# A change to a kernel

A Trainium2 kernel in raw Bass for eight cores. Each change is traced through the code before it is run; then its result is given, and at the end why.

## The inputs

The reference program's inputs, by name, type and shape, before any split over the cores:

~~~text
L0_attn_x: float32 [8, 256, 256]
L0_attn_wq: float32 [256, 2048]
L0_attn_wk: float32 [256, 2048]
L0_attn_wv: float32 [256, 2048]
L0_attn_conv_q: float32 [4, 2048]
L0_attn_conv_k: float32 [4, 2048]
L0_attn_conv_v: float32 [4, 2048]
L0_attn_wfa: float32 [256, 128]
L0_attn_wfb: float32 [128, 16]
L0_attn_wb: float32 [256, 16]
L0_attn_wga: float32 [256, 128]
L0_attn_wgb: float32 [128, 2048]
L0_attn_a_log: float32 [16]
L0_attn_dt_bias: float32 [16]
L0_attn_o_norm_w: float32 [128]
L0_attn_wo: float32 [2048, 256]
L0_attn_ln1_w: float32 [256]
L0_attn_ln2_w: float32 [256]
L0_attn_w_gate: float32 [256, 1024]
L0_attn_w_up: float32 [256, 1024]
L0_attn_w_down: float32 [1024, 256]
L0_ffn_router_w: float32 [256, 8]
L0_ffn_Wa: float32 [8, 256, 128]
L0_ffn_Wb: float32 [8, 128, 256]
~~~

## The kernel

This version passes the check below. Parts that the changes do not touch are left out, as marked.

~~~python
from contextlib import ExitStack
import concourse.bass as bass
from concourse import mybir
F32 = mybir.dt.float32
F32R = mybir.dt.float32r
U32 = mybir.dt.uint32
ALU = mybir.AluOpType
ACT = mybir.ActivationFunctionType
AX = mybir.AxisListType
LOG_EXP = "natural_log_exp_and_others"
SILU = "silu_and_others"
CORES = 8
P = 128
T, D = 256, 256
KT = D // P
TT_ = T // P
# ... lines 17 to 23 left out
PER = 2
UNITS = H // PER
CH = PER * TT_
N = CH * P
WSLOTS = 4
OSLOTS = 2
# ... lines 30 to 43 left out
YSLOTS = 4
# ... lines 45 to 47 left out
def wait(eng, sem, value):
    if value > 0:
        eng.wait_ge(sem, value)
# ... lines 51 to 71 left out
    def wait(self, eng):
        eng.wait_ge(self.sem, self.count)
# ... lines 74 to 87 left out
def allocate(nc, ctx):
# ... lines 89 to 147 left out
    g.ident = sb("ident", [P, P])
    g.ident_r = sb("ident_r", [P, P], F32R)
    g.upto = sb("upto", [P, P])
    g.after = sb("after", [P, P])
# ... lines 152 to 156 left out
    g.onorm = sb("onorm", [P, 1])
# ... lines 158 to 160 left out
    g.gT = room[:].rearrange("p (u n) -> p u n", u=UNITS)
    g.router = sb("router", [P, KT, NE])
    room = sb("projections_or_mlp", [P, WSLOTS * 3 * KT * PER * DH])
# ... lines 164 to 167 left out
    g.wgb = sb("wgb", [LOW, WSLOTS, PER * DH])
    g.wo = sb("wo", [P, OSLOTS, PER, D])
# ... lines 170 to 201 left out
    g.Kd = sb("Kd", [P, UNITS, PER, DH])
# ... lines 203 to 207 left out
    g.Y = [sb(f"Y{i}", [P, CH, P]) for i in range(YSLOTS)]
    g.flat = [sb(f"flat{i}", [P, SUBS, SUB]) for i in range(YSLOTS)]
# ... lines 210 to 214 left out
    g.St = sb("St", [P, PER, DH])
    g.QS = sb("QS", [P, CH, DH])
    g.O = by_chunk(g.conv[2][:])
    g.OG = g.xnT[:].rearrange("p k t -> p (k t)")
    g.og_parts = [rounded("og_hi", "experts_or_gates", 0, [P, UNITS, N]), rounded("og_lo", "Pt", 0, [P, UNITS, N])]
    g.wo_hi = rounded("wo_hi", "qT", 0, [P, UNITS, PER, D])
    g.wo_lo = rounded("wo_lo", "wo", 0, [P, OSLOTS, PER, D])
# ... lines 222 to 238 left out
    g.bank = [ctx.enter_context(nc.psum_tensor(f"bank{i}", [P, N], F32)) for i in range(8)]
# ... lines 240 to 272 left out
def norm_vector(nc, dve, g, S, n, x):
    stats_vector(nc, dve, g, S, n, x, "f", g.f_stats, g.f_mv)
    dve.wait_ge(S("rstd"), n + 1)
    for t in range(TT_):
        nc.vector.tensor_scalar(g.xn[:, t, :], x[:, t, :], g.f_mv[:, t, 0:1], g.rstd[:, t:t + 1], ALU.subtract,
                                ALU.mult).then_inc(S("xn"), 1)
    nc.vector.tensor_tensor(g.q1[:], g.f_mv[:, :, 1], g.rstd[:], ALU.mult).then_inc(*g.v.next())
    g.v.wait(dve)
    nc.vector.tensor_tensor(g.q2[:], g.q1[:], g.rstd[:], ALU.mult).then_inc(*g.v.next())
    g.v.wait(dve)
    nc.vector.tensor_scalar(g.q3[:], g.q2[:], float(D), 1e-24, ALU.mult, ALU.max).then_inc(S("q3"), 1)
def router_vector(nc, dve, g, S, n):
# ... lines 285 to 293 left out
    nc.vector.tensor_tensor(g.diff[:], g.logits[:], g.top[:, :, 0:1].to_broadcast([P, TT_, NE]), ALU.subtract
# ... lines 295 to 300 left out
    nc.vector.tensor_tensor(g.diff2[:], g.diff[:], spread(g.rn[:, :], [P, TT_, NE]), ALU.mult
# ... lines 302 to 314 left out
    nc.vector.tensor_tensor(g.chosen[:], g.ex[:], g.hits[:], ALU.mult).then_inc(*g.v.next())
# ... lines 316 to 320 left out
    nc.vector.scalar_tensor_tensor(out=g.comb[:], in0=g.chosen[:], scalar=0.5,
                                   in1=spread(g.rtotal[:, :], [P, TT_, NE]), op0=ALU.mult, op1=ALU.mult
                                   ).then_inc(*g.v.next())
    g.v.wait(dve)
def weigh(nc, dve, g, S, n, e, x, out):
    dve.wait_ge(S("down"), n * NE + e + 1)
    for t in range(TT_):
        if e > 0:
            dve.wait_ge(S("weighed"), (n * NE + e - 1) * TT_ + t + 1)
        nc.vector.scalar_tensor_tensor(
            out=out[:, t, :], in0=down_bank(g, n, e)[:, t * D:(t + 1) * D], scalar=g.comb[:, t, e:e + 1],
            in1=(x if e == 0 else out)[:, t, :], op0=ALU.mult, op1=ALU.add).then_inc(S("weighed"), 1)
# ... lines 333 to 341 left out
def second_vector(nc, dve, g, S):
    norm_vector(nc, dve, g, S, 1, g.x2)
    dve.wait_ge(S("xn_hi"), 2)
    nc.vector.tensor_tensor(g.xn_parts[1], g.bank[0][:].rearrange("p (k t) -> p k t", k=KT),
                            g.xn_parts[0].bitcast(F32), ALU.subtract).then_inc(S("xn_lo"), 1)
# ... lines 347 to 369 left out
def first_scalar(nc, act, g, S):
    def hidden(p):
        act.wait_ge(S("up"), p + 1)
        nc.scalar.activation(g.first_hidden[p], g.bank[2 + p % 2][:], ACT.Copy).then_inc(S("hc"), 1)
    norm_scalar(nc, act, g, S, 0)
    act.wait_ge(S("xT"), 1)
    nc.scalar.activation(g.xnT[:, 0, :], g.bank[XT_BANKS[0]][:, 0:T], ACT.Copy).then_inc(S("xn_hi"), 1)
# ... lines 377 to 381 left out
def second_scalar(nc, act, g, S):
    norm_scalar(nc, act, g, S, 1)
    act.wait_ge(S("xT"), KT + 1)
    nc.scalar.activation(g.xn_parts[0].rearrange("p k t -> p (k t)"), g.bank[0][:], ACT.Copy).then_inc(S("xn_hi"), 1)
    length_scalar(nc, act, g, S, 1)
    def hidden(p):
        act.wait_ge(S("up"), PAIRS + p + 1)
        wait(act, S("hc_lo"), p - 1)
        nc.scalar.activation(g.hc[p % 2][:], g.bank[2 + p % 2][:], ACT.Copy)
        nc.scalar.activation(g.hidden[p][0], g.bank[2 + p % 2][:], ACT.Copy).then_inc(S("hc"), 1)
# ... lines 392 to 402 left out
def first_tensor(nc, pe, g, S):
    for k in range(KT):
        for t in range(TT_):
            pe.wait_ge(S("xn"), t + 1)
            last = nc.tensor.transpose(g.bank[XT_BANKS[k]][:, t * P:(t + 1) * P], g.xn[:, t, k * P:(k + 1) * P],
                                       g.ident[:])
        last.then_inc(S("xT"), 1)
    warm(nc, g, 2)
# ... lines 411 to 440 left out
def second_tensor(nc, pe, g, S):
    pe.wait_ge(S("xn"), 2 * TT_)
    for k in range(KT):
        for t in range(TT_):
            last = nc.tensor.transpose(g.bank[0][:, k * T + t * P:k * T + (t + 1) * P], g.xn[:, t, k * P:(k + 1) * P],
                                       g.ident[:])
    last.then_inc(S("xT"), 1)
    warm(nc, g, 7)
# ... lines 449 to 479 left out
def second_pool(nc, pool, g, S):
    for p in range(PAIRS):
        for second in range(2):
# ... lines 483 to 486 left out
            nc.gpsimd.tensor_tensor(parts[1], w, parts[0].bitcast(F32), ALU.subtract).then_inc(S("experts_split"), 1)
    for p in range(PAIRS):
        pool.wait_ge(S("hc"), PAIRS + p + 1)
        nc.gpsimd.tensor_tensor(g.hidden[p][1], g.hc[p % 2][:], g.hidden[p][0].bitcast(F32), ALU.subtract
                                ).then_inc(S("hc_lo"), 1)
def gates_vector(nc, dve, g, S):
# ... lines 493 to 502 left out
    for t in range(TT_):
        nc.vector.tensor_scalar(g.xn[:, t, :], g.x1[:, t, :], g.a_mv[:, t, 0:1], g.both[:, t:t + 1],
                                ALU.subtract, ALU.mult).then_inc(S("hid"), 1)
    dve.wait_ge(S("rstd2"), 1)
    for t in range(TT_):
        nc.vector.tensor_scalar(g.res[:, t, :], g.x1[:, t, :], g.a_mv[:, t, 0:1], g.rstd2[:, t:t + 1],
                                ALU.subtract, ALU.mult)
# ... lines 510 to 515 left out
    nc.vector.tensor_scalar(g.zb[:], g.bank[4][:, TT_ * H:2 * TT_ * H].rearrange("p (t h) -> p t h", t=TT_), -1.0, 80.0,
                            ALU.mult, ALU.min).then_inc(S("zb"), 1)
# ... lines 518 to 522 left out
    nc.vector.scalar_tensor_tensor(out=g.decay[:].rearrange("p h t -> p t h"), in0=g.softplus[:], scalar=-1.0,
                                   in1=spread(g.ea[:, :], [P, TT_, H], 1), op0=ALU.mult, op1=ALU.mult
                                   ).then_inc(S("g"), 1)
def beta_vector(nc, dve, g, S):
# ... lines 527 to 531 left out
    nc.vector.tensor_scalar(g.neg_eg[:], g.eg[:], -1.0, None, ALU.mult)
def gates_scalar(nc, act, g, S):
# ... lines 534 to 543 left out
    for k in range(KT):
        last = nc.scalar.activation(g.hT[:, k, :], g.bank[0][:, k * T:(k + 1) * T], ACT.Copy, scale=g.ln1[:, k:k + 1])
    last.then_inc(S("hT"), 1)
    act.wait_ge(S("low"), 1)
    nc.scalar.activation(g.fa[:], g.bank[6][:, 0:T], ACT.Copy).then_inc(S("fa"), 1)
# ... lines 549 to 557 left out
def warm(nc, g, products, bank=7):
    for _ in range(products):
        nc.tensor.matmul(g.bank[bank][:, 0:P], g.ident[:], g.ident[:], start=True, stop=True)
def taps_tensor(nc, pe, g, S):
    pe.wait_ge(S("conv_in"), 48)
    for c in range(3):
        last = nc.tensor.transpose(g.bank[7][:, c * TAPS * H:(c + 1) * TAPS * H], g.conv_rows[:, c, :],
                                   g.ident[0:TAPS * H, 0:TAPS * H])
    last.then_inc(S("conv_T"), 1)
def gates_tensor(nc, pe, g, S):
    pe.wait_ge(S("taps_T"), 1)
    warm(nc, g, 18)
    for k in range(KT):
        for t in range(TT_):
            pe.wait_ge(S("hid"), t + 1)
            last = nc.tensor.transpose(g.bank[0][:, k * T + t * P:k * T + (t + 1) * P], g.xn[:, t, k * P:(k + 1) * P],
                                       g.ident[:])
    last.then_inc(S("hidT"), 1)
    warm(nc, g, 4)
    pe.wait_ge(S("hT"), 1)
    pe.wait_ge(S("small_in"), SMALL_LOADS * 16)
    for w, bank in ((g.wfa, 6), (g.wga, 5)):
        for k in range(KT):
            last = nc.tensor.matmul(g.bank[bank][:, 0:T], w[:, k, :], g.hT[:, k, :], start=(k == 0), stop=(k == KT - 1))
    last.then_inc(S("low"), 1)
def gate_products(nc, pe, g, S):
    for t in range(TT_):
        for k in range(KT):
            nc.tensor.matmul(g.bank[4][:, (TT_ + t) * H:(TT_ + t + 1) * H], g.hT[:, k, t * P:(t + 1) * P],
                             g.wbeta[:, k, :], start=(k == 0), stop=(k == KT - 1))
    pe.wait_ge(S("fa"), 1)
    for t in range(TT_):
        last = nc.tensor.matmul(g.bank[4][:, t * H:(t + 1) * H], g.fa[:, t * P:(t + 1) * P], g.wfb[:], start=True,
                                stop=True)
    last.then_inc(S("gates"), 1)
def decay_sums(nc, pe, g, S):
    pe.wait_ge(S("g"), 1)
    nc.tensor.matmul(g.bank[4][:, P:P + H * TT_], g.upto[:], g.decay[:].rearrange("p h t -> p (h t)"), start=True,
                     stop=True).then_inc(S("sums"), 1)
def decay_matrix(nc, pe, g, S, u):
    if u == 0:
        pe.wait_ge(S("gateT"), 1)
        pe.wait_ge(S("taps_T"), 1)
    pe.wait_ge(S("gm"), u + 1)
    wait(pe, S("Pt"), u - 1)
    bank = g.bank[6 + u % 2]
    nc.tensor.matmul(bank[:], g.after[:], g.gm[u % GM], start=True, stop=False)
    nc.tensor.matmul(bank[:], g.ident_r[:], spread(g.far_r[:, :], [P, CH, P], 1), start=False, stop=True
                     ).then_inc(S("D"), 1)
# ... lines 607 to 616 stand in the diff
    for c in range(CH):
        for q in (0, 2):
            last = nc.tensor.matmul(g.bank[1][sub(q + 1), c * SUB:(c + 1) * SUB], g.Lt[sub(q), a, c, sub(q + 1)],
                                    g.TT[sub(q), c, sub(0)], start=True, stop=True,
                                    tile_position=(q * SUB, (q + 1) * SUB))
    last.then_inc(S("F"), 1)
def turn_values(nc, pe, g, S, a):
    wait(pe, S("Vn"), a)
    for j in range(CH):
        last = nc.tensor.transpose(g.bank[0][:, j * P:(j + 1) * P], g.vT[:, a, j * P:(j + 1) * P], g.ident[:])
    last.then_inc(S("VT"), 1)
def finish_pairs(nc, pe, g, S, a):
    Y, bM = g.Y[a % YSLOTS], g.bank[1]
    pe.wait_ge(S(f"y_in{a % YSLOTS}"), (a // YSLOTS + 1) * 16 * SUBS)
    pe.wait_ge(S("F1"), a + 1)
    for c in range(CH):
        for q in (0, 2):
            nc.tensor.matmul(bM[sub(q), c * SUB:(c + 1) * SUB], g.F1[sub(q + 1), c, :], Y[sub(q + 1), c, sub(q + 1)],
                             start=True, stop=True, tile_position=((q + 1) * SUB, q * SUB))
        last = nc.tensor.matmul(bM[sub(1), (CH + c) * SUB:(CH + c + 1) * SUB], Y[sub(1), c, sub(1)],
                                g.F1[sub(1), c, :], start=True, stop=True, tile_position=(SUB, SUB))
    last.then_inc(S("X"), 1)
def merge_halves(nc, pe, g, S, a):
    pe.wait_ge(S("merged"), a + 1)
    for c in range(CH):
        last = nc.tensor.matmul(g.bank[1][LOW_HALF, c * 2 * SUB:(c + 1) * 2 * SUB], g.Lt[UP, a, c, LOW_HALF],
                                g.TT[UP, c, :], start=True, stop=True, tile_position=(0, 2 * SUB))
    last.then_inc(S("F'"), 1)
def finish_halves(nc, pe, g, S, a):
    pe.wait_ge(S("F2"), a + 1)
    for c in range(CH):
        last = nc.tensor.matmul(g.bank[1][UP, c * 2 * SUB:(c + 1) * 2 * SUB], g.F2[LOW_HALF, c, :],
                                g.Y[a % YSLOTS][LOW_HALF, c, LOW_HALF], start=True, stop=True,
                                tile_position=(2 * SUB, 0))
    last.then_inc(S("X'"), 1)
def copy_inverses(nc, act, g, S, u):
# ... lines 653 to 659 stand in the diff
    act.wait_ge(S("F"), a + 1)
    for q in (1, 3):
        last = nc.scalar.activation(g.F1[sub(q)], g.bank[1][sub(q), 0:CH * SUB].rearrange("p (c i) -> p c i", c=CH),
                                    ACT.Copy)
    last.then_inc(S("F1"), 1)
def copy_merged(nc, act, g, S, a):
    act.wait_ge(S("X"), a + 1)
    nc.scalar.activation(g.TT[sub(1), :, sub(0)],
                         g.bank[1][sub(1), CH * SUB:2 * CH * SUB].rearrange("p (c i) -> p c i", c=CH),
                         ACT.Copy, scale=-1.0)
    for q in (2, 0):
        last = nc.scalar.activation(g.Y[a % YSLOTS][sub(q), :, sub(q + 1)],
                                    g.bank[1][sub(q), 0:CH * SUB].rearrange("p (c i) -> p c i", c=CH), ACT.Copy,
                                    scale=-1.0)
        if q == 2:
            last.then_inc(S("merged"), 1)
def copy_lower_half(nc, act, g, S, a):
    act.wait_ge(S("F'"), a + 1)
    nc.scalar.activation(g.F2[LOW_HALF], g.bank[1][LOW_HALF, 0:CH * 2 * SUB].rearrange("p (c i) -> p c i", c=CH),
                         ACT.Copy).then_inc(S("F2"), 1)
def copy_halves(nc, act, g, S, a):
    act.wait_ge(S("X'"), a + 1)
    nc.scalar.activation(g.Y[a % YSLOTS][UP, :, LOW_HALF],
                         g.bank[1][UP, 0:CH * 2 * SUB].rearrange("p (c i) -> p c i", c=CH), ACT.Copy, scale=-1.0
                         ).then_inc(S("Y"), 1)
def cols(u):
    return slice(u * CH, (u + 1) * CH)
VECTOR_TAPS = (3, 3, 2)
def taps_done(u, c, steps=None):
    return u * sum(VECTOR_TAPS) + sum(VECTOR_TAPS[:c]) + (VECTOR_TAPS[c] if steps is None else steps)
def front_vector(nc, dve, g, S):
    def tap(u, c, step):
        s = step + TAPS - VECTOR_TAPS[c]
        if step == 0:
            dve.wait_ge(S("tap"), 3 * u + c + 1)
        else:
            dve.wait_ge(S("taps"), taps_done(u, c, step))
        for hh in range(PER):
            at = hh * T
            out = g.conv[c][:, at + s:at + T]
            last = nc.vector.scalar_tensor_tensor(
                out=out, in0=g.bank[c][:, at:at + T - s],
                scalar=g.taps[:, c * TAPS + TAPS - 1 - s, u * PER + hh:u * PER + hh + 1], in1=out, op0=ALU.mult,
# ... lines 703 to 710 left out
    def norm_beta(u):
        g.v.wait(dve)
        nc.vector.tensor_tensor(g.cs[:, cols(u)], g.rk[:, cols(u)],
                                g.beta[:].rearrange("p h t -> p (h t)")[:, cols(u)], ALU.mult).then_inc(*g.v.next())
    def lower(u):
# ... lines 716 to 718 left out
        for j in range(CH):
            last = nc.vector.scalar_tensor_tensor(
                out=g.Lt[:, u, j, :], in0=g.bank[5][:, j * P:(j + 1) * P], scalar=g.cs[:, u * CH + j:u * CH + j + 1],
                in1=g.Pt[:, u, j, :], op0=ALU.mult, op1=ALU.mult)
        last.then_inc(S("Lt"), 1)
    def scores(u):
        dve.wait_ge(S("KQ"), u + 1)
        dve.wait_ge(S("Kd"), u + 1)
        dve.wait_ge(S("Lt"), u + 1)
        nc.vector.tensor_tensor(g.Pt[:, u], by_chunk(g.bank[6][:]), g.Pt[:, u], ALU.mult).then_inc(S("QK"), 1)
# ... lines 729 to 757 left out
def front_scalar(nc, act, g, S):
    def tap(u, c):
        act.wait_ge(S("qkv"), 3 * u + c + 1)
        wait(act, S("qkv_silu"), 3 * (u - 1) + c + 1)
        for s, room in ((0, g.conv[c]), (1, g.second))[:TAPS - VECTOR_TAPS[c]]:
# ... lines 763 to 765 left out
            for hh in range(PER):
                at = hh * T
                last = nc.scalar.activation(room[:, at + s:at + T], g.bank[c][:, at:at + T - s], ACT.Copy,
                                            scale=g.taps[:, c * TAPS + TAPS - 1 - s, u * PER + hh:u * PER + hh + 1])
# ... lines 770 to 782 left out
    def keys(u):
        act.wait_ge(S("Pt"), u + 1)
        for i in range(PER):
            j = i * TT_
            last = nc.scalar.activation(g.Kd[:, u, i, :], g.bank[3][:, j * P:(j + 1) * P], ACT.Copy,
                                        scale=g.Pt[:, u, j, P - 1:P])
        last.then_inc(S("Kd"), 1)
# ... lines 790 to 792 left out
    def square_room(u):
        return by_chunk(g.gT[:, u, :]) if u < UNITS - 1 else by_chunk(g.conv[2][:])
    def gate(u):
        act.wait_ge(S("gate"), u + 1)
        wait(act, S("q2s"), u + (u < UNITS - 1))
        nc.scalar.activation(g.gT[:, u, :], g.bank[7][:], ACT.Silu).then_inc(S("gT"), 1)
# ... lines 799 to 838 left out
def front_tensor(nc, pe, g, S):
    def project(u, c):
        pe.wait_ge(S(f"unit_in{u % WSLOTS}"), (u // WSLOTS + 1) * 64)
        wait(pe, S("taps"), taps_done(u - 1, c))
        for hh in range(PER):
            for k in range(KT):
                last = nc.tensor.matmul(g.bank[c][:, hh * T:(hh + 1) * T],
                                        g.wqkv[:, u % WSLOTS, c, k, hh * DH:(hh + 1) * DH], g.hT[:, k, :],
                                        start=(k == 0), stop=(k == KT - 1))
        last.then_inc(S("qkv"), 1)
    def turn(u, bank, x, name):
        for j in range(CH):
            last = nc.tensor.transpose(bank[:, j * P:(j + 1) * P], x[:, u, j * P:(j + 1) * P], g.ident[:])
# ... lines 852 to 857 left out
    def gate(u):
        wait(pe, S("gT"), u)
        for hh in range(PER):
            last = nc.tensor.matmul(g.bank[7][:, hh * T:(hh + 1) * T], g.wgb[:, u % WSLOTS, hh * DH:(hh + 1) * DH],
                                    g.gateT[:], start=True, stop=True)
        last.then_inc(S("gate"), 1)
    project(0, 0)
    gate_products(nc, pe, g, S)
    project(0, 1)
    decay_sums(nc, pe, g, S)
    project(0, 2)
    for u in range(UNITS):
        decay_matrix(nc, pe, g, S, u)
    for r in range(1, UNITS + 1):
        front, u = r < UNITS, r - 1
        if front:
            project(r, 0)
        if r == 1:
            project(r, 1)
        pe.wait_ge(S("qkv_silu"), 3 * u + 2)
        wait(pe, S("k2"), u)
        wait(pe, S("Kd"), u)
# ... lines 880 to 882 left out
        if not front:
            gate(u)
            pe.wait_ge(S("taps"), taps_done(UNITS - 1, 1))
            turn_inverses(nc, pe, g, S, 0)
        if front and r > 1:
            project(r, 1)
# ... lines 889 to 898 left out
        if not front:
            turn_values(nc, pe, g, S, 0)
            finish_pairs(nc, pe, g, S, 0)
        if front:
            project(r, 2)
        if front:
            gate(u)
    pe.wait_ge(S("taps"), taps_done(UNITS - 1, 2))
    warm(nc, g, 4, 2)
    merge_halves(nc, pe, g, S, 0)
    warm(nc, g, 2, 2)
    finish_halves(nc, pe, g, S, 0)
    warm(nc, g, 2, 2)
def lb_slot(z):
    return z % 3
def vector_steps(z):
    return 2 * sum(SHARE[:z + 1])
def pool_steps(z):
    return 2 * sum(SUB - 1 - x for x in SHARE[:z + 1])
def invert(eng, ops, own, outer, g, S, z, j):
    Lb, Y = g.Lb[lb_slot(z)], g.Yb[:, z]
    if j == 0:
        eng.wait_ge(S(f"lb_in{lb_slot(z)}"), (z // 3 + 1) * 16 * SETS)
    elif j == SHARE[z]:
        eng.wait_ge(S("vector_inv"), vector_steps(z))
    width = j // SETS + 1
    shape = [P, width, SUB - 1 - j]
    terms = outer[:, 0:shape[1] * shape[2]].rearrange("b (x i) -> b x i", x=width)
    wait(eng, own.sem, own.count)
    ops.tensor_tensor(terms, spread(Lb[:, j, j + 1:], shape, 1), spread(Y[:, 0:width, j], shape), ALU.mult
                      ).then_inc(*own.next())
    own.wait(eng)
    ops.tensor_tensor(Y[:, 0:width, j + 1:], Y[:, 0:width, j + 1:], terms, ALU.subtract).then_inc(*own.next())
SPLIT_UNITS = UNITS - 2
def back_vector(nc, dve, g, S):
    turns = [(z, j) for z in range(BATCHES) for j in range(SHARE[z])]
    steps = Steps(S("vector_inv"))
    def some_steps(r, part):
        if r < len(ROUND_STEPS):
# ... lines 938 to 944 stand in the diff
            j = hh * TT_ + t
            last = nc.vector.scalar_tensor_tensor(
                out=g.res[:, t, :], in0=g.bank[6 + hh][:, t * D:(t + 1) * D],
                scalar=g.fo[:, p * CH + j:p * CH + j + 1], in1=g.res[:, t, :], op0=ALU.mult, op1=ALU.add)
            if t == TT_ - 1 or (p, hh) == (UNITS - 1, PER - 1):
                last.then_inc(S("added"), 1)
    for r in range(UNITS + 3):
        a, b, o, p = r, r - 1, r - 2, r - 3
        if 0 <= b < UNITS:
            dve.wait_ge(S("W0"), b + 1)
            wait(dve, S("Om"), b - 1)
# ... lines 956 to 972 stand in the diff
            dve.wait_ge(S("nk"), 1)
            wait(dve, S("W1"), a - 1)
# ... lines 975 to 980 stand in the diff
                last = nc.vector.scalar_tensor_tensor(
                    out=g.Vn[b % 2][:, j, :], in0=g.bank[3][:, j * DH:(j + 1) * DH],
# ... lines 983 to 989 stand in the diff
            dve.wait_ge(S("W1"), b + 1)
            nc.vector.tensor_tensor(half(g.U[b % 2], 1), half(by_chunk(g.bank[2][:]), 1),
                                    spread(g.cs[:, cols(b)].rearrange("p (b c) -> p b c", c=TT_)[:, :, 1],
                                           [P, PER, DH]), ALU.mult).then_inc(S("U1"), 1)
        if 0 <= o < UNITS:
            dve.wait_ge(S("so"), o + 1)
# ... lines 996 to 1010 stand in the diff
            dve.wait_ge(S("QSo"), b + 1)
            wait(dve, S("OT"), b)
            wait(dve, S("so"), b)
            nc.vector.tensor_tensor(g.O, by_chunk(g.bank[4][:]), g.QS[:], ALU.add).then_inc(S("O"), 1)
        some_steps(r, 3)
def key_lengths(nc, act, g, S):
    nc.scalar.preload_act_table_set(LOG_EXP)
    act.wait_ge(S("ssq"), UNITS)
    nc.scalar.activation(g.lnk[:], g.ssq[:], ACT.Ln).then_inc(*g.a.next())
    g.a.wait(act)
    nc.scalar.activation(g.nk[:], g.lnk[:], ACT.Exp, scale=0.5).then_inc(S("nk"), 1)
def back_scalar(nc, act, g, S):
    for r in range(1, UNITS + 2):
        a, b, o = r, r - 1, r - 2
        if a < UNITS:
            copy_pairs(nc, act, g, S, a)
        if a < UNITS:
            copy_merged(nc, act, g, S, a)
        if 0 <= b < UNITS:
            act.wait_ge(S("S"), b + 1)
            nc.scalar.activation(g.St[:], half(by_chunk(g.bank[2][:]), 1), ACT.Copy).then_inc(S("St"), 1)
        if a < UNITS:
            copy_lower_half(nc, act, g, S, a)
        if 0 <= o < SPLIT_UNITS:
            act.wait_ge(S("OG"), o + 1)
            nc.scalar.activation(g.og_parts[0][:, o, :], g.bank[5][:], ACT.Copy).then_inc(S("split_high"), 1)
        if 0 <= o < UNITS:
            act.wait_ge(S("O"), o + 1)
            for j in range(CH):
                last = nc.scalar.activation(g.vT[:, o, j * P:(j + 1) * P], g.O[:, j, :], ACT.Square,
                                            accum_out=g.so[:, o * CH + j:o * CH + j + 1])
            last.then_inc(S("so"), 1)
        if 0 <= b < UNITS:
            act.wait_ge(S("QSm"), b + 1)
            wait(act, S("O"), b)
            act.wait_ge(S("QS_blank"), 1)
            for j in (1, 3):
                last = nc.scalar.activation(g.QS[:, j, :], g.bank[4][:, j * DH:(j + 1) * DH], ACT.Copy,
                                            scale=g.eg[:, b * CH + j:b * CH + j + 1])
# ... lines 1050 to 1058 stand in the diff
            act.wait_ge(S("eo"), o + 1)
            nc.scalar.activation(g.lno[:, cols(o)], g.eo[:, cols(o)], ACT.Ln).then_inc(*g.a.next())
            g.a.wait(act)
# ... lines 1062 to 1068 stand in the diff
        if o == 0:
            pe.wait_ge(S("gT"), UNITS)
# ... lines 1071 to 1077 stand in the diff
                last = three_products(nc, out, lambda part, k: g.og_parts[part][:, o, j * P:(j + 1) * P],
                                      lambda part, k: (g.wo_hi[:, o], g.wo_lo[:, o % OSLOTS])[part][:, hh, :], 1)
# ... lines 1080 to 1091 stand in the diff
            pe.wait_ge(S("Vn"), b + 1)
            wait(pe, S("U1"), b)
            for j in (0, 2):
# ... lines 1095 to 1102 stand in the diff
            for j in range(CH):
                last = nc.tensor.transpose(g.bank[5][:, j * P:(j + 1) * P], g.O[:, j, :], g.ident[:])
# ... lines 1105 to 1128 stand in the diff
                    last = nc.tensor.matmul(bank[:, j * DH:(j + 1) * DH], x[:, b, j * P:(j + 1) * P], g.St[:, i, :],
                                            start=True, stop=True)
# ... lines 1131 to 1147 stand in the diff
        if carry:
            pe.wait_ge(S("U1"), b + 1)
            pe.wait_ge(S("QSo"), b + 1)
            if b == 0:
                pe.wait_ge(S("QK"), UNITS)
            for j in range(CH):
                last = nc.tensor.matmul(bO[:, j * DH:(j + 1) * DH], g.Pt[:, b, j, :], U[:, j, :], start=True, stop=True)
# ... lines 1155 to 1162 stand in the diff
        last = nc.vector.tensor_scalar(g.xn[:, t, :], g.res[:, t, :], g.rms2[:, t:t + 1], None, ALU.mult)
    last.then_inc(S("h2"), 1)
    nc.vector.tensor_tensor(g.x2[:], g.x1[:], g.res[:], ALU.add).then_inc(S("x12"), 1)
    for k in range(KT):
        dve.wait_ge(S("h2T"), k + 1)
        nc.vector.scalar_tensor_tensor(out=g.h_parts[1][:, k, :], in0=g.bank[(0, 6)[k]][:, 0:T],
                                       scalar=g.ln2[:, k:k + 1], in1=g.h_parts[0][:, k, :].bitcast(F32), op0=ALU.mult, op1=ALU.subtract
                                       ).then_inc(S("h2_lo"), 1)
    for p in range(NM // 2):
        dve.wait_ge(S("silu"), p + 1)
        dve.wait_ge(S("mup"), p + 1)
        nc.vector.tensor_tensor(g.act_m[p % 2][:], g.bank[3 + p % 2][:], g.act_g[p % 2][:], ALU.mult
                                ).then_inc(S("act_m"), 1)
        dve.wait_ge(S("act_hi"), p + 1)
        wait(dve, S("mdown"), p - 1)
        nc.vector.tensor_tensor(g.act_lo[p % 2], g.act_m[p % 2][:], g.act_hi[p % 2].bitcast(F32), ALU.subtract
                                ).then_inc(S("act_lo"), 1)
    dve.wait_ge(S("mdown"), NM // 2)
    dve.wait_ge(S("x12"), 1)
    nc.vector.tensor_tensor(g.x2[:], g.x2[:], by_tile(g.bank[5]), ALU.add).then_inc(S("x2"), 1)
    dve.wait_ge(S("x2"), 1)
def mlp_scalar(nc, act, g, S):
    for t in range(TT_):
        act.wait_ge(S("added"), UNITS * PER + t)
        last = nc.scalar.activation(g.act_g[0][:, t * D:(t + 1) * D], g.res[:, t, :], ACT.Square,
                                    accum_out=g.ms[:, t:t + 1])
    last.then_inc(S("ms"), 1)
    act.wait_ge(S("ms"), 1)
    nc.scalar.activation(g.lnm[:], g.ms[:], ACT.Ln, scale=1.0 / D, bias=EPS).then_inc(*g.a.next())
    g.a.wait(act)
    nc.scalar.activation(g.rms2[:], g.lnm[:], ACT.Exp, scale=-0.5).then_inc(S("rms2"), 1)
    nc.scalar.preload_act_table_set(SILU)
    act.wait_ge(S("h2x"), 1)
    for k in range(KT):
        nc.scalar.activation(g.h_parts[0][:, k, :], g.bank[(0, 6)[k]][:, 0:T], ACT.Copy, scale=g.ln2[:, k:k + 1]
                             ).then_inc(S("h2T"), 1)
    for p in range(NM // 2 + 1):
        if p < NM // 2:
            act.wait_ge(S("mgate"), p + 1)
            wait(act, S("act_m"), p - 1)
            nc.scalar.activation(g.act_g[p % 2][:], g.bank[1 + p % 2][:], ACT.Silu).then_inc(S("silu"), 1)
        if p > 0:
            act.wait_ge(S("act_m"), p)
            wait(act, S("mdown"), p - 2)
            nc.scalar.activation(g.act_hi[(p - 1) % 2], g.act_m[(p - 1) % 2][:], ACT.Copy).then_inc(S("act_hi"), 1)
    nc.scalar.preload_act_table_set(LOG_EXP)
def mlp_tensor(nc, pe, g, S):
    pe.wait_ge(S("added"), UNITS * PER + TT_ - 1)
    warm(nc, g, 6)
    pe.wait_ge(S("h2"), 1)
    for k in range(KT):
        for t in range(TT_):
            last = nc.tensor.transpose(g.bank[(0, 6)[k]][:, t * P:(t + 1) * P], g.xn[:, t, k * P:(k + 1) * P], g.ident[:])
# ... lines 1216 to 1218 left out
        for w, bank, sem, used in ((g.gate_parts, 1, "mgate", "silu"), (g.up_parts, 3, "mup", "act_m")):
# ... lines 1220 to 1247 left out
    warm(nc, g, 15)
def split_mlp(nc, pool, g, S):
# ... lines 1250 to 1252 left out
    for w, parts, units in ((g.w_gate, g.gate_parts, 0), (g.w_up, g.up_parts, UNITS // 2),
# ... lines 1254 to 1256 left out
        for i in range(PIECES):
            nc.gpsimd.tensor_copy(piece(parts[0], i), piece(w, i)).then_inc(*g.p.next())
            g.p.wait(pool)
            last = nc.gpsimd.tensor_tensor(piece(parts[1], i), piece(w, i), piece(parts[0], i).bitcast(F32),
                                           ALU.subtract)
        last.then_inc(S("mlp_split"), 1)
SMALL_LOADS = 4 + 2 + 2 * KT + 1
def program(nc, d):
    with ExitStack() as ctx:
        S = Semaphores(nc, ctx)
# ... lines 1267 to 1271 left out
        def _(sp):
# ... lines 1273 to 1283 left out
            sp.dma_start(g.onorm[:], d["o_norm_w"].rearrange("(p a) -> p a", a=1)).then_inc(S("small_in"), 16)
            for c, src in enumerate((d["conv_q"], d["conv_k"], d["conv_v"])):
                sp.dma_start(g.conv_rows[:, c, :], src.rearrange("t (h p) -> (t h) p", p=P)).then_inc(S("conv_in"), 16)
            def load_front(u):
                n = slice(u * PER * DH, (u + 1) * PER * DH)
# ... lines 1289 to 1291 left out
            def load_gate(u):
                sp.dma_start(g.wgb[:, u % WSLOTS, :], d["wgb"][:, u * PER * DH:(u + 1) * PER * DH]
                             ).then_inc(S(f"unit_in{u % WSLOTS}"), 16)
            def load_out(u):
                sp.dma_start(g.wo[:, u % OSLOTS], d["wo"][u * PER * DH:(u + 1) * PER * DH, :].rearrange(
                    "(h p) n -> p h n", p=P)).then_inc(S(f"wo_in{u % OSLOTS}"), 16)
# ... lines 1298 to 1300 left out
            for u in range(OSLOTS):
                load_out(u)
            shape = "(z s i c r) x -> z s i c r x"
            size = dict(z=BATCHES, s=SUBS, i=BATCH, c=CH, r=SUB)
            Ld, Yd = (x.rearrange(shape, **size) for x in (d["l_dram"], d["y_dram"]))
            l_flat, y_flat = (x.rearrange("(z b r) x -> z b r x", z=BATCHES, r=SUB) for x in (d["l_dram"], d["y_dram"]))
            y_rows = d["y_dram"].rearrange("(z s i b) x -> z i s b x", z=BATCHES, s=SUBS, i=BATCH)
            def blocks_out(u):
                sp.wait_ge(S("Lt"), u + 1)
                for s in range(SUBS):
                    sp.dma_start(Ld[u // BATCH, s, u % BATCH].rearrange("c r x -> r c x"),
                                 g.Lt[s * SUB:(s + 1) * SUB, u, :, s * SUB:(s + 1) * SUB]
                                 ).then_inc(S(f"l_out{u // BATCH % 2}"), 16)
            def blocks_in(z):
                sp.wait_ge(S(f"l_out{z % 2}"), (z // 2 + 1) * 16 * SUBS * BATCH)
                if lb_slot(z) == FAR_BATCH:
                    sp.wait_ge(S("D"), UNITS)
                elif z > FAR_BATCH:
                    sp.wait_ge(S("inv"), pool_steps(lb_slot(z)))
                for k in range(SETS):
                    sp.dma_start(g.Lb[lb_slot(z)][k * BLOCKS:(k + 1) * BLOCKS], l_flat[z]
                                 ).then_inc(S(f"lb_in{lb_slot(z)}"), 16)
            def inverses_out(z):
                sp.wait_ge(S("inv"), pool_steps(z))
                for k in range(SETS):
                    sp.dma_start(y_flat[z].rearrange("b (m k) i -> k b m i", k=SETS)[k],
                                 g.Yb[k * BLOCKS:(k + 1) * BLOCKS, z]).then_inc(S(f"y_out{z % 2}"), 16)
            def inverses_in(u):
                sp.wait_ge(S(f"y_out{u // BATCH % 2}"), (u // BATCH // 2 + 1) * 16 * SETS)
                sp.wait_ge(S("blank"), 1)
                wait(sp, S("W1"), u - YSLOTS + 1)
                sp.dma_start(g.flat[u % YSLOTS][:], y_rows[u // BATCH, u % BATCH].rearrange("s b x -> b s x")
                             ).then_inc(S(f"flat_in{u % YSLOTS}"), 16)
                for s in range(SUBS):
                    sub = slice(s * SUB, (s + 1) * SUB)
                    sp.dma_start(g.Y[u % YSLOTS][sub, :, sub], Yd[u // BATCH, s, u % BATCH].rearrange("c r x -> r c x")
                                 ).then_inc(S(f"y_in{u % YSLOTS}"), 16)
            def load_next_front(u):
                sp.wait_ge(S("qkv"), 3 * (u - WSLOTS) + 3)
                load_front(u)
# ... lines 1341 to 1347 stand in the diff
                    load_next_front(u + WSLOTS)
                blocks_out(u)
                if u == 5:
                    inverses_out(0)
                if u % BATCH == BATCH - 1 and u < UNITS - 1:
                    blocks_in(u // BATCH)
                if u == 5:
                    inverses_in(0)
                    inverses_in(1)
            blocks_in(3)
            inverses_out(1)
            inverses_in(2)
            inverses_in(3)
# ... lines 1361 to 1370 stand in the diff
            load_next_out(4)
            inverses_in(6)
            inverses_in(7)
            for u in range(5, UNITS):
                load_next_out(u)
            sp.wait_ge(S("OG"), UNITS)
            ffn_load(sp, g, S, d)
            for t in range(TT_):
                sp.wait_ge(S("weighed"), (2 * NE - 1) * TT_ + t + 1)
                sp.dma_start(out_rows[:, t], g.x1[:, t]).then_inc(S("out"), 16)
            sp.wait_ge(S("out"), 16 * TT_)
        @block.gpsimd
        def _(pool):
            nc.gpsimd.memset(g.ident[:], 0.0).then_inc(*g.p.next())
            nc.gpsimd.memset(g.upto[:], 1.0).then_inc(*g.p.next())
            nc.gpsimd.memset(g.mask[:, 0, :], 1.0).then_inc(*g.p.next())
            nc.gpsimd.memset(g.mask[:, 1, :], 0.0).then_inc(*g.p.next())
            g.p.wait(pool)
            nc.gpsimd.affine_select(out=g.ident[:], in_=g.ident[:], compare_op=ALU.not_equal, fill=1.0, base=0,
                                    pattern=[[-1, P]], channel_multiplier=1).then_inc(S("masks"), 1)
            nc.gpsimd.affine_select(out=g.upto[:], in_=g.upto[:], compare_op=ALU.is_ge, fill=0.0, base=0,
                                    pattern=[[1, P]], channel_multiplier=-1).then_inc(S("masks"), 1)
            nc.gpsimd.affine_select(out=g.mask[:, 0, :], in_=g.mask[:, 0, :], compare_op=ALU.is_ge, fill=0.0, base=-1,
                                    pattern=[[-1, P]], channel_multiplier=1).then_inc(S("masks"), 1)
            nc.gpsimd.affine_select(out=g.mask[:, 1, :], in_=g.mask[:, 1, :], compare_op=ALU.is_ge, fill=FAR, base=0,
                                    pattern=[[1, P]], channel_multiplier=-1).then_inc(S("masks"), 1)
            nc.gpsimd.iota(g.iota[:], pattern=[[1, NE]], base=0, channel_multiplier=0,
                           allow_small_or_imprecise_dtypes=True).then_inc(S("iota"), 1)
            nc.gpsimd.memset(g.Yb[:], 0.0).then_inc(*g.p.next())
            g.p.wait(pool)
            for k in range(SETS):
                part = g.Yb[k * BLOCKS:(k + 1) * BLOCKS]
                nc.gpsimd.affine_select(out=part, in_=part, compare_op=ALU.not_equal, fill=1.0, base=k,
                                        pattern=[[0, BATCHES], [SETS, WIDE], [-1, SUB]], channel_multiplier=0
                                        ).then_inc(*g.p.next())
            g.p.wait(pool)
            for x in [*g.Y, g.TT]:
                last = nc.gpsimd.memset(x[:], 0.0)
            last.then_inc(S("blank"), 1)
            nc.gpsimd.memset(g.QS[:], 0.0).then_inc(S("QS_blank"), 1)
            def masked_decays(u):
                wait(pool, S("D"), u - GM + 1)
                nc.gpsimd.tensor_tensor(g.gm[u % GM], spread(g.upto[:, :], [P, CH, P], 1),
                                        spread(g.decay[:].rearrange("p h t -> p (h t)")[:, cols(u)], [P, CH, P]),
                                        ALU.mult).then_inc(S("gm"), 1)
# ... lines 1416 to 1419 left out
            nc.gpsimd.memset(g.second[:].rearrange("p (h t) -> p h t", h=PER)[:, :, 0:1], 0.0
# ... lines 1421 to 1460 left out
        def _(pe):
            pe.wait_ge(S("masks"), 1)
            warm(nc, g, 10)
# ... lines 1464 to 1470 left out
def ffn_masks(nc, dve, g, S):
# ... lines 1472 to 1474 left out
    nc.vector.tensor_copy(g.ident_r[:], g.ident[:]).then_inc(S("masks_r"), 1)
_INS = ['wq', 'wk', 'wv', 'conv_q', 'conv_k', 'conv_v', 'wfa', 'wfb', 'wb', 'wga', 'wgb', 'a_log', 'dt_bias',
        'o_norm_w', 'wo', 'ln1_w', 'ln2_w', 'w_gate', 'w_up', 'w_down']
# ... lines 1478 to 1499 left out
~~~

## The check

Each version is built for the chip and then run in the instruction-level simulator with its race detector on. The run must end, and the outputs must be finite and agree with the reference within bounds. A version can fail by a data race, a semaphore race, a deadlock, NaN or inf, wrong values, a read of memory that it has not written, or a refusal by the build. The simulator fills memory that was never written with NaN and refuses most reads of bytes that still belong to an earlier tile.

## Change 1, to the kernel above

~~~diff
--- before.py
+++ after.py
@@ -607,10 +607,12 @@
 def sub(q):
     return slice(q * SUB, (q + 1) * SUB)
 UP, LOW_HALF = slice(0, 2 * SUB), slice(2 * SUB, P)
+def turned_bank(g, u):
+    return g.bank[3 if u else 1]
 def turn_inverses(nc, pe, g, S, u):
     pe.wait_ge(S(f"flat_in{u % YSLOTS}"), (u // YSLOTS + 1) * 16)
-    wait(pe, S("Y"), u)
-    nc.tensor.transpose(g.bank[1][:, 0:P], g.flat[u % YSLOTS][:].rearrange("p s x -> p (s x)"), g.ident[:]
+    wait(pe, S("R1"), u - 1)
+    nc.tensor.transpose(turned_bank(g, u)[:, 0:P], g.flat[u % YSLOTS][:].rearrange("p s x -> p (s x)"), g.ident[:]
                         ).then_inc(S("YT"), 1)
 def merge_pairs(nc, pe, g, S, a):
     pe.wait_ge(S("TT"), a + 1)
@@ -653,7 +655,7 @@
     act.wait_ge(S("YT"), u + 1)
     wait(act, S("F'"), u)
     act.wait_ge(S("blank"), 1)
-    turned = g.bank[1][:, 0:P].rearrange("p (c i) -> p c i", c=CH)
+    turned = turned_bank(g, u)[:, 0:P].rearrange("p (c i) -> p c i", c=CH)
     nc.scalar.activation(g.TT[sub(1), :, sub(1)], turned[sub(1)], ACT.Copy)
     nc.scalar.activation(g.TT[:, :, sub(0)], turned, ACT.Copy).then_inc(S("TT"), 1)
 def copy_pairs(nc, act, g, S, a):
@@ -938,7 +940,7 @@
             for _ in range(min(ROUND_STEPS[r][part], len(turns))):
                 invert(dve, nc.vector, steps, g.outer[1], g, S, *turns.pop(0))
     def add_projected(p, hh):
-        dve.wait_ge(S("proj"), p + 1 + (hh if p == UNITS - 1 else 0))
+        dve.wait_ge(S("proj"), p * PER + hh + 1)
         dve.wait_ge(S("fo"), p + 1)
         wait(dve, S("added"), p * PER + hh)
         for t in range(TT_):
@@ -956,17 +958,8 @@
             nc.vector.tensor_tensor(half(g.U[b % 2], 0), half(by_chunk(g.bank[2][:]), 0),
                                     spread(g.cs[:, cols(b)].rearrange("p (b c) -> p b c", c=TT_)[:, :, 0],
                                            [P, PER, DH]), ALU.mult).then_inc(S("U0"), 1)
-        if 0 <= p < UNITS:
+        if p >= UNITS - 2:
             add_projected(p, 0)
-            if o != UNITS - 1:
-                add_projected(p, 1)
-        if 0 <= o < UNITS:
-            dve.wait_ge(S("OT"), o + 1)
-            dve.wait_ge(S("gT"), o + 1)
-            wait(dve, S("proj"), o)
-            nc.vector.scalar_tensor_tensor(out=g.bank[5][:] if o < SPLIT_UNITS else g.OG, in0=g.bank[5][:],
-                                           scalar=g.onorm[:, 0:1], in1=g.gT[:, o, :], op0=ALU.mult, op1=ALU.mult
-                                           ).then_inc(S("OG"), 1)
         some_steps(r, 0)
         if a < UNITS:
             dve.wait_ge(S("VT"), a + 1)
@@ -975,6 +968,16 @@
             nc.vector.tensor_tensor(g.Vn[a % 2], by_chunk(g.bank[0][:]),
                                     spread(g.nk[:, cols(a)], [P, CH, DH]), ALU.mult).then_inc(S("Vn"), 1)
         some_steps(r, 1)
+        if 0 <= o < UNITS:
+            dve.wait_ge(S("OT"), o + 1)
+            dve.wait_ge(S("gT"), o + 1)
+            if o == UNITS - 1:
+                dve.wait_ge(S("proj"), o * PER)
+            nc.vector.scalar_tensor_tensor(out=g.bank[5][:] if o < SPLIT_UNITS else g.OG, in0=g.bank[5][:],
+                                           scalar=g.onorm[:, 0:1], in1=g.gT[:, o, :], op0=ALU.mult, op1=ALU.mult
+                                           ).then_inc(S("OG"), 1)
+        if 0 <= p < UNITS - 2:
+            add_projected(p, 0)
         if 0 <= b < UNITS:
             dve.wait_ge(S("KS"), b + 1)
             for j in (1, 3):
@@ -983,7 +986,7 @@
                     scalar=g.neg_eg[:, b * CH + j:b * CH + j + 1], in1=g.Vn[b % 2][:, j, :], op0=ALU.mult, op1=ALU.add)
             last.then_inc(S("R1"), 1)
         if 0 <= o < SPLIT_UNITS:
-            dve.wait_ge(S("split_high"), 2 * o + 2)
+            dve.wait_ge(S("split_high"), 2 * o + 1)
             nc.vector.tensor_tensor(g.og_parts[1][:, o, :], g.bank[5][:], g.og_parts[0][:, o, :].bitcast(F32), ALU.subtract
                                     ).then_inc(S("split_low"), 1)
         if 0 <= b < UNITS:
@@ -996,15 +999,15 @@
             dve.wait_ge(S("cq"), 1)
             nc.vector.scalar_tensor_tensor(out=g.eo[:, cols(o)], in0=g.so[:, cols(o)], scalar=1.0 / DH,
                                            in1=g.cq[:, cols(o)], op0=ALU.mult, op1=ALU.add).then_inc(S("eo"), 1)
-        if o == UNITS - 1:
+        if 0 <= p < UNITS:
             add_projected(p, 1)
         if r == 0:
             dve.wait_ge(S("q2s"), UNITS)
             nc.vector.tensor_scalar(g.cq[:], g.q2sum[:], EPS, float(DH) * EPS, ALU.add, ALU.mult).then_inc(S("cq"), 1)
         some_steps(r, 2)
-        if 0 <= b < SPLIT_UNITS:
-            dve.wait_ge(S("split_high"), 2 * b + 1)
-            nc.vector.tensor_tensor(g.wo_lo[:, b % OSLOTS], g.wo[:, b % OSLOTS], g.wo_hi[:, b].bitcast(F32), ALU.subtract
+        if 0 <= o < SPLIT_UNITS:
+            dve.wait_ge(S("split_high"), 2 * o + 2)
+            nc.vector.tensor_tensor(g.wo_lo[:, o % OSLOTS], g.wo[:, o % OSLOTS], g.wo_hi[:, o].bitcast(F32), ALU.subtract
                                     ).then_inc(S("split_low"), 1)
         if 0 <= b < UNITS:
             dve.wait_ge(S("Om"), b + 1)
@@ -1050,9 +1053,9 @@
             last.then_inc(S("QSo"), 1)
         if a < UNITS:
             copy_halves(nc, act, g, S, a)
-        if 0 <= b < SPLIT_UNITS:
-            act.wait_ge(S(f"wo_in{b % OSLOTS}"), (b // OSLOTS + 1) * 16)
-            nc.scalar.activation(g.wo_hi[:, b], g.wo[:, b % OSLOTS], ACT.Copy).then_inc(S("split_high"), 1)
+        if 0 <= o < SPLIT_UNITS:
+            act.wait_ge(S(f"wo_in{o % OSLOTS}"), (o // OSLOTS + 1) * 16)
+            nc.scalar.activation(g.wo_hi[:, o], g.wo[:, o % OSLOTS], ACT.Copy).then_inc(S("split_high"), 1)
         if a + 1 < UNITS:
             copy_inverses(nc, act, g, S, a + 1)
         if 0 <= o < UNITS:
@@ -1062,7 +1065,7 @@
             nc.scalar.activation(g.fo[:, cols(o)], g.lno[:, cols(o)], ACT.Exp, scale=-0.5).then_inc(S("fo"), 1)
 def back_tensor(nc, pe, g, S):
     bW, bS, bO = g.bank[2], g.bank[3], g.bank[4]
-    def project(o, hh):
+    def project(o, hh, tiles=range(TT_)):
         pe.wait_ge(S(f"wo_in{o % OSLOTS}"), (o // OSLOTS + 1) * 16)
         pe.wait_ge(S("OG"), o + 1)
         wait(pe, S("added"), (o - 1) * PER + hh + 1 if o else 0)
@@ -1071,7 +1074,7 @@
             pe.wait_ge(S("QK"), UNITS)
         if o < SPLIT_UNITS:
             pe.wait_ge(S("split_low"), 2 * o + 2)
-        for t in range(TT_):
+        for t in tiles:
             j = hh * TT_ + t
             out = g.bank[6 + hh][:, t * D:(t + 1) * D]
             if o < SPLIT_UNITS:
@@ -1080,12 +1083,16 @@
             else:
                 last = nc.tensor.matmul(out, g.OG[:, j * P:(j + 1) * P], g.wo[:, o % OSLOTS, hh, :], start=True,
                                         stop=True)
-        if hh == PER - 1 or o == UNITS - 1:
+        if t == TT_ - 1:
             last.then_inc(S("proj"), 1)
-    turn_inverses(nc, pe, g, S, 1)
+    def turn_next(a):
+        turn_values(nc, pe, g, S, a)
+        turn_inverses(nc, pe, g, S, a)
+    pe.wait_ge(S("Kd"), UNITS)
+    turn_next(1)
     for r in range(1, UNITS + 2):
-        a, b, o = r, r - 1, r - 2
-        merge, carry, read = a < UNITS, 0 <= b < UNITS, 0 <= o < UNITS
+        a, b, o, p = r, r - 1, r - 2, r - 3
+        merge, carry, read, write = a < UNITS, 0 <= b < UNITS, 0 <= o < UNITS, 0 <= p < UNITS - 2
         if carry:
             Yb, Vn, U = g.Y[b % YSLOTS], g.Vn[b % 2], g.U[b % 2]
             pe.wait_ge(S("Y"), b + 1)
@@ -1095,8 +1102,11 @@
                 last = nc.tensor.matmul(bW[:, j * DH:(j + 1) * DH], Yb[:, j, :], Vn[:, j, :], start=True, stop=True)
             last.then_inc(S("W0"), 1)
         if merge:
-            turn_values(nc, pe, g, S, a)
             merge_pairs(nc, pe, g, S, a)
+        if write:
+            project(p, 0)
+        elif merge:
+            warm(nc, g, 3)
         if read:
             pe.wait_ge(S("O"), o + 1)
             wait(pe, S("OG"), o)
@@ -1105,24 +1115,23 @@
             last.then_inc(S("OT"), 1)
         if merge:
             finish_pairs(nc, pe, g, S, a)
-        if r == 1:
-            warm(nc, g, 2)
         if carry:
             pe.wait_ge(S("U0"), b + 1)
             for i, j in enumerate((0, 2)):
                 last = nc.tensor.matmul(bW[:, (j + 1) * DH:(j + 2) * DH], g.Kd[:, b, i, :], U[:, j, :], start=True,
                                         stop=True)
             last.then_inc(S("S"), 1)
+        if write:
+            project(p, 1, [0])
+        elif merge:
+            warm(nc, g, 1)
         if merge:
             merge_halves(nc, pe, g, S, a)
-        if r == 1:
-            warm(nc, g, 1)
         if carry:
             pe.wait_ge(S("St"), b + 1)
             wait(pe, S("R1"), b)
             wait(pe, S("O"), b)
             if b == 0:
-                pe.wait_ge(S("Kd"), UNITS)
                 pe.wait_ge(S("q2s"), UNITS)
             for x, bank, sem in ((g.kT, bS, "KS"), (g.qT, bO, "QSm")):
                 for i, j in enumerate((1, 3)):
@@ -1131,17 +1140,20 @@
                 last.then_inc(S(sem), 1)
         if merge:
             finish_halves(nc, pe, g, S, a)
-        if r == UNITS:
-            project(o, 0)
         if carry:
             pe.wait_ge(S("R1"), b + 1)
             for j in (1, 3):
                 last = nc.tensor.matmul(bW[:, j * DH:(j + 1) * DH], Yb[:, j, :], Vn[:, j, :], start=True, stop=True)
             last.then_inc(S("W1"), 1)
+        if a + 1 < UNITS:
+            turn_next(a + 1)
+        if write:
+            project(p, 1, [1])
         if r == UNITS + 1:
             warm(nc, g, 4, 0)
-        if read and r != UNITS:
+        if o >= UNITS - 2:
             project(o, 0)
+        if o == UNITS - 1:
             project(o, 1)
         if r == 1:
             warm(nc, g, 1)
@@ -1155,8 +1167,6 @@
             last.then_inc(S("Om"), 1)
         if r == UNITS:
             project(o, 1)
-        if a + 1 < UNITS:
-            turn_inverses(nc, pe, g, S, a + 1)
 def mlp_vector(nc, dve, g, S):
     dve.wait_ge(S("rms2"), 1)
     for t in range(TT_):
@@ -1341,7 +1351,7 @@
                 sp.wait_ge(S("gate"), u - WSLOTS + 1)
                 load_gate(u)
             def load_next_out(u):
-                sp.wait_ge(S("proj"), u - OSLOTS + 1)
+                sp.wait_ge(S("proj"), (u - OSLOTS + 1) * PER)
                 load_out(u)
             for u in range(UNITS):
                 if u + WSLOTS < UNITS:
@@ -1361,10 +1371,10 @@
             sp.wait_ge(S("qkv"), 3 * UNITS)
             sp.dma_start(g.w_gate, d["w_gate"].rearrange("(k p) n -> p k n", p=P)).then_inc(S("mlp_in"), 16)
             sp.dma_start(g.w_up, d["w_up"].rearrange("(k p) n -> p k n", p=P)).then_inc(S("mlp_in"), 16)
-            load_next_out(2)
             inverses_out(2)
             inverses_in(4)
             inverses_in(5)
+            load_next_out(2)
             sp.dma_start(g.w_down, d["w_down"].rearrange("(m p) n -> p m n", p=P)).then_inc(S("mlp_in"), 16)
             load_next_out(3)
             inverses_out(3)
~~~

### Trace

1. The diff, hunk by hunk.
   - `turned_bank(g, u)`: the transposed inverses of unit 0 stay in bank 1, the others move to bank 3. The wait `S("Y"), u` becomes `S("R1"), u - 1`.
   - `copy_inverses`: reads the same new bank.
   - `add_projected`: waits `proj` at `p * PER + hh + 1`.
   - `back_vector`: the OG product moves after `some_steps(r, 1)`. `add_projected(p, 0)` moves, and `add_projected(p, 1)` goes late. The split waits become `2 * o + 1` and `2 * o + 2`, and `wo_lo` moves from b to o.
   - `back_scalar`: `wo_hi` moves from b to o.
   - `back_tensor`: `project` gains `tiles` and increments when `t == TT_ - 1`. It is delayed to p = r - 3 for p < UNITS - 2. `turn_next` groups values and inverses, and the warm calls move.
   - SP: `load_next_out` waits `(u - OSLOTS + 1) * PER`, and `load_next_out(2)` moves behind `inverses_in(5)`.

2. Sizes. PER = 2, TT_ = 2, CH = 4, N = 512, OSLOTS = 2 and YSLOTS = 4 are printed. H is left out, but SP calls `inverses_in(7)` and `load_next_out(u)` for `range(5, UNITS)`, and `blocks_in(3)` together with `u % BATCH` fits eight units. UNITS is taken as 8; the printed SP calls already need unit 7.

3. Bank 3: can the transposed inverses meet KS? In round r, PE writes KS to columns j = 1 and 3 of bank 3, and DVE reads them for R1. Then PE does W1 after `pe.wait_ge(S("R1"), b + 1)`, that is R1 >= r. `turn_inverses(r + 1)` waits R1 >= r, the same count, so DVE's read is over. The next KS comes in round r + 1, after `merge_pairs`, whose `pe.wait_ge(S("TT"), a + 1)` is met by the last ACT read of the transposed block. For u = 1, `pe.wait_ge(S("Kd"), UNITS)` precedes the write, so ACT's reads of bank 3 in `keys` are done. The bank × quadrant collisions that the Trainium skill warns of under PSUM are kept off here.

4. Bank 1: the removed Y wait protected it from `copy_halves(a - 1)`. In round r the carry block runs `pe.wait_ge(S("Y"), b + 1)`, Y >= r, ahead of `merge_pairs(r)`. That is the same count, so it still holds.

5. Split counts. ACT in round 2 emits the OG high part of o = 0 (split_high 1), then `wo_hi[0]` (2). DVE waits 1 for the OG low part and 2 for `wo_lo`, leaving split_low at 2. `project(0, 0)` in round 3 waits split_low >= 2. For o = 5 the counts are 11 and 12. They agree.

6. Bank 5: does the next OT overwrite what the split still reads? `OT(o + 1)` waits O >= o + 2. DVE issues that O in round o + 2, after the split's subtraction, which itself waited on ACT's copy. No overlap follows. The removed `proj` wait guarded `g.OG` in SBUF, which only units 6 and 7 use. For o = 7, `dve.wait_ge(S("proj"), 14)` waits until unit 6 has been read.

7. The `proj` count. `project(p, 0)` adds one. `project(p, 1, [0])` ends with t = 0 and adds none. `project(p, 1, [1])` adds one. So proj is 2 after round 3, 4 after round 4, and 6 after the last projection of round 5. `add_projected(p, 1)` waits 2p + 2, after both tiles of bank 7, so DVE does not read it while PE writes.

8. The later projections change when SP may go on. SP issues, in order: `inverses_out(2)`, `inverses_in(4)` (W1 >= 1), `inverses_in(5)` (W1 >= 2), `load_next_out(2)` (proj >= 2), w_down, `load_next_out(3)` (proj >= 4), `inverses_out(3)`, `load_next_out(4)`, `inverses_in(6)`, `inverses_in(7)`. Each wait blocks this one queue. For u = 4 the wait is `(4 - 2 + 1) * PER` = 6.

9. Rounds 3 and 4 on PE. In round 3, `turn_next(4)` waits `flat_in0` >= 32. `inverses_in(4)` supplies it once W1 reaches 1, reached in round 1. `project(0, 1, [1])` then brings proj to 2 and SP loads output weight 2. In round 4, `turn_next(5)` waits `flat_in1` >= 32, from `inverses_in(5)`, which SP issued before its proj wait. Then proj reaches 4 and `load_next_out(3)` passes. These rounds go through.

10. Round 5: a = 5, p = 2. PE runs `project(2, 0)` (proj 5), `project(2, 1, [0])` (still 5), W1, then

    `if a + 1 < UNITS: turn_next(a + 1)`

    before `if write: project(p, 1, [1])`. `turn_inverses(6)` waits `flat_in2` >= (6 // 4 + 1) * 16 = 32. Only `inverses_in(2)` and `inverses_in(6)` add to `flat_in2`, 16 each, so it stands at 16. SP cannot issue `inverses_in(6)`, because it is held in `load_next_out(4)` at proj >= 6. proj is 5, and the sixth increment belongs to `project(2, 1, [1])`, behind the waiting PE transpose in program order. PE waits for SP and SP waits for PE.

11. Can anything else release it? `proj` is incremented only in `project`, on PE, whose matmuls the Trainium skill describes under TensorE as starting and completing in program order. `flat_in2` has no other source in the printed code. Before the change, proj counted units, and `load_next_out(4)` needed 3. Unit 2 was projected in round 4 and the inverse of unit 6 came at the end of round 5, so no cycle existed then.

12. Remaining places. `warm(nc, g, 3)` in rounds 1 and 2 writes bank 7, which ACT reads for `gT`. It now follows `merge_pairs`, no longer `finish_pairs`. Where ACT issues `gate(7)` relative to `copy_inverses(1)` is left out, so no fault can be shown there. `wo_hi[o]` over `qT` is written a round later than before, after ACT has waited on QSm of that unit, so it becomes safer.

13. Weighing. The cycle in round 5 is certain on every schedule: PE at `flat_in2` >= 32, SP at proj >= 6. The warm placement is only a possibility that hidden lines decide. The forecast is that the run stops with PE and SP waiting on each other in round 5, before any output is stored.

Verdict before the run: it deadlocks (chance of passing: 4 in 100).

### Result

The version deadlocked.

~~~text
DeadlockException: Deadlock detected!
simulate(): machine quiescent with 17 timeline(s) still parked — deadlock:
  core 0 I-1609: parked on SemWait { wait: SyncWait { sync_type: semaphore, id: 139, ant_name: Some("proj"), wait_mode: sem_ge_imm, wait_value: Some(6), wait_reg: None }, receive_overhead_ns: 11 }
  core 0 I-2433: parked on SemWait { wait: SyncWait { sync_type: semaphore, id: 241, ant_name: Some("YT"), wait_mode: sem_ge_imm, wait_value: Some(7), wait_reg: None }, receive_overhead_ns: 4 }
  core 0 I-282: parked on SemWait { wait: SyncWait { sync_type: semaphore, id: 139, ant_name: Some("proj"), wait_mode: sem_ge_imm, wait_value: Some(6), wait_reg: None }, receive_overhead_ns: 0 }
  core 0 I-3565: parked on SemWait { wait: SyncWait { sync_type: semaphore, id: 134, ant_name: Some("flat_in2"), wait_mode: sem_ge_imm, wait_value: Some(32), wait_reg: None }, receive_overhead_ns: 12 }
  core 0 I-860: parked on SemWait { wait: SyncWait { sync_type: semaphore, id: 153, ant_name: Some("F'"), wait_mode: sem_ge_imm, wait_value: Some(8), wait_reg: None }, receive_overhead_ns: 35 }
[cut]
~~~

## Trying a fix

Trace step 10 found it. `flat_in2` >= 32 is `turn_inverses(6)` on PE; `proj` >= 6 is SP in `load_next_out(4)` and also DVE in `add_projected(2, 1)`; `YT` >= 7 is `copy_inverses(6)`. `F'` >= 8 is likely Pool's, in left-out lines. SP must issue `inverses_in(6)` before waiting for `proj`.

~~~diff
--- before.py
+++ after.py
@@ -1379,7 +1379,7 @@
             load_next_out(3)
             inverses_out(3)
-            load_next_out(4)
             inverses_in(6)
             inverses_in(7)
+            load_next_out(4)
             for u in range(5, UNITS):
                 load_next_out(u)
~~~

The two inverse loads need W1 >= 3 and W1 >= 4, reached by round 4, so `flat_in2` reaches 32 before the sixth `proj`. Output weight 4 is first needed in round 6, after `proj` 6 in round 5. Their slots keep their own guards, and no space changes. The remaining risks are inversion steps behind DVE's `proj` wait and the moved warm products on bank 7, both resting on left-out lines; they look smaller than the closed cycle. Chance of passing: 84 in 100.

The patched version passed the check.

The run confirms that the patch cures the cycle (the patched version was not run on a chip). It adds no wait and keeps the whole change; weight 4 is only issued after both inverse loads. "SP must issue `inverses_in(6)` before waiting for `proj`" is too strong: SP still waits for `proj` 4 first, and PE could instead run `project(p, 1, [1])` before `turn_next(a + 1)`. Giving `F'` to Pool is a guess at left-out lines.

## Why change 1 failed

SP and PE each take their waits in program order, so a load must not stand behind a count that PE raises only after using that load. Before the change `load_next_out(4)` needed three projected units, reached in round 4, and the turn for unit 6 stood at the end of round 5. The Trainium skill's hang guide lists unsatisfiable semaphore waits as a cause of hangs, so a chip would hang too (not run).

The trace in hindsight. The forecast was right. Step 10 decided it, with steps 8 and 11 supplying SP's order and the absence of another source. Step 2 inferred UNITS = 8 from printed calls, since H is left out; the counts in the message fit it. Step 3 rests partly on left-out users of bank 3. Step 12 is wrong that moving `wo_hi` makes it safer: before the change ACT also waited on QSm of the same unit before it wrote `wo_hi[b]`, so that order was already kept. Its doubt over the warm writes to bank 7 depends on a left-out order; those lines stand unchanged in the patched version, which raised no race in the simulator, and that settles nothing for a chip.

To carry over. When a change moves a load on a shared in-order DMA-issuing queue, the use of a load, or the count that such a load waits for, check that nothing ahead of the needed increment in its engine's program order needs, directly or through another engine, a load issued later on that queue, and run this for every trip, since here rounds 3 and 4 passed and round 5 did not.
